# Residual ReLU linear layer over x, its sequence mean and conditioning vector

A Trainium2 kernel in Tile, and a series of changes to it. Each change is traced through the code, then its result is given.

The kernel computes x + relu([x, mean(x), cond, cond] · W + b) for 4 rows of 1024 × 512, as 32 output tiles of 128 positions. Each tile of x is transposed, by TensorE for units 0 to 2 and by VectorE in 32 × 32 blocks for the rest, then split into an F32R part in `his` and a remainder in `los`; three matmuls per 128-wide slice of the contraction accumulate hi·hi, lo·hi and hi·lo in one of five `ps_o` banks (the last tile is cut into two halves, each in a bank of its own). ScalarE's accumulator output collects the column sums in `sums`, from which `to{r}`, `m{r}.{j}` and `pb{r}` build one broadcast bias per row that also carries b and the conditioning term. Tiles leave PSUM through `parks`, or for the last four directly, are rectified, added to x in place and stored. The string `ORDER` fixes the sequence in which tasks are issued, and dependencies between accesses to the same tile or bank are recorded in that sequence.

## The reference

~~~python
import numpy as np
import jax
import jax.numpy as jnp
def _softmax(x, axis=-1):
    return jax.nn.softmax(x, axis=axis)
def _gelu(x):
    return jax.nn.gelu(x, approximate=True)
def _silu(x):
    return jax.nn.silu(x)
def _sigmoid(x):
    return jax.nn.sigmoid(x)
def _layernorm(x, axis=-1, eps=1e-05):
    m = jnp.mean(x, axis=axis, keepdims=True)
    v = jnp.var(x, axis=axis, keepdims=True)
    return (x - m) / jnp.sqrt(v + eps)
def _scatter_add(tgt, idx, src, axis=0):
    return tgt.at[idx].add(src)
def _segment_sum(src, seg, n):
    return jax.ops.segment_sum(src, seg, n)
kernel_name = 'mk_cond_resid_d1_seqx_r2_4806c4'
def setup_inputs(seed: int=0):
    np.random.seed(seed)
    _w = jnp.asarray
    def _rec_inputs():
        import jax
        import jax.numpy as jnp
        _rk = jax.random.key(seed)
        x = 0.000341 + 1 * jax.random.normal(jax.random.fold_in(_rk, 1), (4, 1024, 512), jnp.float32)
        _lenS = 1024 - jax.random.randint(jax.random.fold_in(_rk, 7), (4,), 0, max(1, 1024 // 4) + 1, jnp.int32)
        _lenS2 = 1024 - jax.random.randint(jax.random.fold_in(_rk, 8), (4,), 0, max(1, 1024 // 4) + 1, jnp.int32)
        cond_512 = -0.003599 + 1.01223 * jax.random.normal(jax.random.fold_in(_rk, 11), (4, 256), jnp.float32)
        return (x, cond_512)
    x, cond_512 = _rec_inputs()
    def _L0_cond_setup():
        import jax, jax.numpy as jnp
        import numpy as np
        B, L, D = (8, 1024, 512)
        key = jax.random.key(seed)
        k0, k1, k2, k3 = jax.random.split(key, 4)
        hidden0 = jax.random.normal(k0, (B, D // 2), dtype=jnp.float32)
        hidden1 = jax.random.normal(k1, (B, D // 2), dtype=jnp.float32)
        x = jax.random.normal(k2, (B, L, D), dtype=jnp.float32)
        W = jax.random.normal(k3, (3 * D, D), dtype=jnp.float32) * (1.0 / np.sqrt(3 * D))
        b = jnp.zeros((D,), dtype=jnp.float32)
        return {'hidden0': hidden0, 'hidden1': hidden1, 'x': x, 'W': W, 'b': b}
    _L0_cond_all = _L0_cond_setup()
    _L0_cond_in = {k: v for k, v in _L0_cond_all.items() if k in ('W', 'b')}
    del _L0_cond_all
    return {'x': x, 'cond_512': cond_512, 'L0_cond_W': _L0_cond_in['W'], 'L0_cond_b': _L0_cond_in['b']}
def reference(x, cond_512, L0_cond_W, L0_cond_b):
    import jax
    import jax.numpy as jnp
    def _L0_cond_ref(hidden0, hidden1, x, W, b):
        import jax, jax.numpy as jnp
        import numpy as np
        B, L, D = (8, 1024, 512)
        hidden = jnp.concatenate([hidden0, hidden1], axis=-1)
        x_mean = jnp.mean(x, axis=1, keepdims=True)
        ones_L = jnp.ones((1, L, 1), dtype=x.dtype)
        fused = jnp.concatenate([x, x_mean * ones_L, hidden[:, None, :] * ones_L], axis=-1)
        relation = jax.nn.relu(jnp.einsum('bld,do->blo', fused, W) + b)
        return relation
    x = x + _L0_cond_ref(cond_512, cond_512, x, L0_cond_W, L0_cond_b)
    return x
_drawn_inputs = setup_inputs
def setup_inputs(seed=0):
    import zlib
    import numpy as np
    out = dict(_drawn_inputs(seed))
    spreads = {'L0_cond_b': (0.0, 0.1)}
    factors = {}
    for name, (base, spread) in spreads.items():
        noise = np.random.default_rng([zlib.crc32(name.encode()), seed]).standard_normal(out[name].shape)
        drawn = base * np.exp(spread * noise) if base else spread * noise
        out[name] = jnp.asarray(drawn.astype(out[name].dtype))
    for name, factor in factors.items():
        out[name] = (out[name] * factor).astype(out[name].dtype)
    return out
~~~

## The kernel

This version passes the check below.

~~~python
from contextlib import ExitStack
import concourse.bass as bass
import concourse.tile as tile
from concourse import mybir
from concourse._compat import with_exitstack
from concourse.masks import make_identity
F32 = mybir.dt.float32
F32R = mybir.dt.float32r
BF16 = mybir.dt.bfloat16
AF = mybir.ActivationFunctionType
ALU = mybir.AluOpType
AX = mybir.AxisListType
PSUM = bass.MemoryType.PSUM
WAYS = "KKKKKKKKKKKKBBBBBBBBBBBBBBBBIIII"
ORDER = """
W0@a fill W1@a X0.0 X0.1 W2 fill relu fill W3 fill X0.2 fill Z3.1 fill y0.0@d y0.1@a y0.2@p fill T0.0 T0.1 Z3.2 h0.0
T0.2 T0.3 fill wh0r@d h0.1 wh0l@d p0.0.0 wl0r@p l0.0@d h0.2 wl0l@p y1.0@d y1.1@a p0.0.1 h0.3 l0.1@d T1.0 T1.1 T1.2
T1.3 l0.2@d l0.3@d h1.0 p0.0.2 l1.0@d h1.1 p1.0.0 Z3.3 h1.2 p1.0.2 wh1@d h1.3 p1.0.1 Z3.0 p0.1.0 wl1@p wh2@a l1.1@d
p1.1.0 p0.1.1 l1.2@d wh3@a p1.1.1 p0.2.0 wl2@p l1.3@d p1.2.0 p0.2.1 wl3@d C p1.2.1 p0.1.2 p1.1.2 V p0.3.0 B p1.3.0
p0.3.1 p1.3.1 y3.0@d y2.0@a p0.2.2 p1.2.2 T2.2 T2.0 T2.3 T2.1 h2.2 l2.2@d h2.0 p0.3.2 l2.0@d p1.3.2 h2.3 l2.3@d h2.1
l2.1@d Z4.0 Z4.2 Z4.3 p3.2 p2.0 Z4.1 p2.3 p2.2 T3.0 p3.1 T3.3 h3.0 T3.1 p3.0 h3.3 l3.0@d p2.1 h3.1 l3.3@p t3 p3.3 T3.2
M1 K2@d l3.1@p M0 K1@a p4.0 t2 M2 h3.2 ac0@p p6.0 M3 l3.2@d K0@a p4.3 Z5.2 t0 K3@d p5.3 t1 Z5.3 ac1@d g0.0 p7.2 p6.2
d0.0 Z5.0 g0.1 p5.2 d0.1 g1.0 p5.0 Z5.1 T4.1 T4.3 p5.1 d1.0 T4.2 p6.3 K5@a Z6.0 T4.0 as0 p4.2 to0 g1.1 p7.3 Z6.3 h4.1
m0.0 p6.1 g2.0 l4.1@p m0.1 p4.1 Z6.2 h4.2 m0.2 p7.1 K4@a m0.3 h4.3 p7.0 Z6.1 K6@a p8.1 l4.3@p l4.2@d h4.0 X4.1 p10.1
f0 Z7.2 d1.1 p9.1 fa0 Z7.1 p10.3 l4.0@d vh0 d2.0 p8.2 g2.1 vl0 Z7.0 p11.2 K7@a T5.3 d2.1 p11.3 T5.2 h5.3 Z7.3 p8.0
T5.0 l5.3@p T5.1 pb0 p10.0 bc0@a h5.0 p10.2 b1@p h5.1 X1.1 l5.0@d p9.3 X2.0 h5.2 b2@d p9.0 as1 Z8.2 to1 p9.2 r1@a
l5.1@p l5.2@d p12.3 r2@a X1.0 m1.0 K9@a p8.3 Z8.0 F1@p T6.3 p11.0 T6.1 h6.3 p12.2 b0@p m1.1 h6.1 p12.0 T6.2 K8@a p12.1
b3@p g3.0 T6.0 p11.1 K10@a m1.2 Z9.3 h6.2 d3.0 p13.1 Z8.3 m1.3 h6.0 p14.0 Z8.1 l6.0@d f1 b4@p p13.3 r0@a l6.2@d p14.1
r3@a T7.2 l6.3@p p15.0 fa1 Z9.2 p13.0 T7.0 vh1 F2@p p15.1 K11@a vl1 X5.0 p13.2 F0@d Z9.0 b6@p p15.2 S1 T7.3 pb1 X5.1
l6.1@p p14.3 bc1@a as2 p14.2 K13 F3@p r6@a p16.0 K12 h7.3 p15.3 K14 h7.2 l7.3@p T7.1 p17.0 b5@d h7.1 p19.3 b9@p h7.0
p17.3 r4@a l7.0@d p19.2 to2 g3.1 l7.2@d F4@p p16.2 r5@a m2.0 p18.3 K15 b8@p S4 p18.2 Z9.1 m2.1 p16.3 X3.1 d3.1 m2.2
p19.0 m2.3 p18.1 F5@p T8.0 p16.1 f2 fa2 p20.3 b11@p S5 T8.3 S2 p17.2 vh2 X3.0 h8.0 vl2 p17.1 F6@p X2.1 h8.3 S3 T8.2
p19.1 l7.1@d b7@p S6 p20.0 X4.0 pb2 S0 p18.0 bc2@a l8.3@p X7.0 h8.2 p20.2 K17 r7@a p20.1 K16 as3 F7@p p22.2 T8.1
l8.0@d p21.3 h8.1 T9.0 S7 r8@a p21.1 l8.1@p X6.1 K19 r11@a p22.1 r9@a l8.2@d b10@p p22.0 r14@a K18 p21.2 r13@a T9.1
h9.0 p24.2 F13@p T9.2 h9.1 p24.1 T9.3 h9.2 F8@p F9@d p21.0 r15@a p24.0 r10@a F11@p S8 K20 h9.3 p22.3 S13 K21 r17@a
p23.1 X6.0 to3 r21@a p23.0 F10@p m3.0 r18@a p23.3 r20@a m3.1 p26.1 l9.3@p m3.2 p25.0 K22 F21@p p23.2 m3.3 r22@a p26.2
F15@p f3 S21 p24.3 S11 r12@a fa3 p27.3 S10 F17@p K23 S15 vh3 p25.1 S9 r16@a vl3 p25.2 r19@a F16@p r23@a p26.0 l9.0@d
p25.3 F19@p S16 pb3 X7.1 p26.3 bc3@a S17 F12@p P28 p27.1 K25 p27.2 l9.2@d P30 F18@p p28.2 F14@d r25@a p30.2 l9.1@p K26
p28.0 S14 S18 F25@d P31l p27.0 S19 F23@p r26@a p30.0 K24 S25 p31.2l F26@p S23 K27 p31.0l r24@a S12 p31.1l P29 p31.3l
F20@p p30.3 P31r F31l F22@d S31l p29.1 S26 p28.1 S20 r27@d S22 p29.0 F24@d F27@p p28.3 p29.3 F28 S24 p30.1 S27 S28
p29.2 F30 p31.1r F29 S30 p31.0r p31.3r S29 p31.2r F31r S31r
""".split()
@with_exitstack
def kernel_body(
    ctx: ExitStack,
    tc: tile.TileContext,
    x: bass.AP,
    cond: bass.AP,
    W: bass.AP,
    b: bass.AP,
    out: bass.AP,
):
    nc = tc.nc
    B, L, D = x.shape
    H = cond.shape[1]
    P, Q, NQ = 128, 32, 4
    J = D // P
    KH = H // P
    NK = L // P
    NT = B * NK
    LAST = NT - 1
    HALF = D // 2
    S_BUFS, O_BANKS, Z_BUFS, X_SLOTS, PARKS = 14, 5, 3, 6, 12
    E = 4
    UNITS = [(0, 1), (1, 1), (2, 2)] + [(t, 4) for t in range(4, NT, 4)]
    BY_PE = (0, 1, 2)
    Y_PARTS = {0: [(0, 1), (1, 1), (2, 2)], 1: [(0, 2), (2, 2)]}
    X_SLOT = [2, 3, 4, 5, 0, 1, 2, 3]
    X_PARTS = {0: [(0, 1), (1, 1), (2, 2)]}
    W_SLOT, COND_SLOT = 0, 1
    big = ctx.enter_context(tc.tile_pool(name="big", bufs=1))
    banks = ctx.enter_context(tc.tile_pool(name="banks", bufs=1, space=PSUM))
    ctx.enter_context(tc.manual_schedule())
    def sb(name, shape, dtype=F32):
        return big.tile(shape, dtype, name=name)
    xs = [sb(f"x{i}", [P, 4, D]) for i in range(X_SLOTS)]
    zs = [sb(f"z{i}", [P, 4 * NQ, P]) for i in range(Z_BUFS)]
    w_hi = sb("w_hi", [P, J, D], F32R)
    w_lo = sb("w_lo", [P, J, D], F32R)
    w_mean = sb("w_mean", [P, J, D])
    his = [sb(f"hi{i}", [P, D], F32R) for i in range(S_BUFS)]
    los = [sb(f"lo{i}", [P, D], F32R) for i in range(S_BUFS)]
    parks = [sb(f"o{i}", [P, D]) for i in range(PARKS)]
    biases = [sb(f"bias{r}", [P, D]) for r in range(B)]
    wc = sb("wc", [P, KH, D])
    turned = [sb(f"xT{i}", [P, D]) for i in range(2)]
    terms = [sb(f"term{i}", [P, D]) for i in range(2)]
    conds = [sb(f"cond{i}", [P, D]) for i in range(2)]
    fold = sb("fold", [P // 2, D])
    v_acc = sb("v_acc", [P, D], F32R)
    b_sb = sb("b_sb", [P, D])
    c_sb = biases[B - 1][:Q, :H]
    ones = sb("ones", [P, P], F32R)
    warm = sb("warm", [P, P], BF16)
    cT = sb("cT", [P, KH, Q])
    sums = sb("sums", [P, B, J, 4])
    tot = sb("tot", [P, B, J])
    pre = sb("pre", [P, J, 2])
    one = sb("one", [P, 1])
    ident = terms[1][:, :P]
    ps_o = [banks.tile([P, D], F32, name=f"po{i}") for i in range(O_BANKS)]
    ps_x = [banks.tile([P, D], F32, name=f"px{i}") for i in range(2)]
    acc = banks.tile([P, D], F32, name="acc")
    nc_of = {"d": nc.vector, "a": nc.scalar, "p": nc.gpsimd}
    xv = x.rearrange("r (k p) d -> r p k d", p=P)
    ov = out.rearrange("r (k p) d -> r p k d", p=P)
    zv = x.rearrange("r (n t) (i d) -> r i t n d", t=Q, i=NQ)
    Wv = W.rearrange("(s q j e) o -> s j q e o", s=3, j=J, e=E)
    nc.vector.memset(warm, 0.0)
    nc.vector.memset(one, 1.0)
    nc.vector.memset(c_sb, 0.0)
    nc.vector.memset(sums, 0.0)
    make_identity(nc, ident)
    nc.gpsimd.memset(b_sb, 0.0)
    nc.gpsimd.memset(ones.bitcast(F32), 1.0)
    def fill():
        nc.tensor.matmul(
            ps_o[2], lhsT=warm, rhs=warm.rearrange("p (o d) -> p o d", o=1).to_broadcast([P, 4, P]),
            start=True, stop=True,
        )
    tasks = {}
    def task(name):
        def put(f):
            assert name not in tasks, name
            tasks[name] = f
        return put
    def dma(e, **kw):
        (nc.scalar if e == "a" else nc.sync).dma_start(**kw)
    def x_tile(t):
        return xs[X_SLOT[t // 4]][:, t % 4, :]
    unit_of = [u for u, (_, n) in enumerate(UNITS) for _ in range(n)]
    row_units = [[u for u, (t, _) in enumerate(UNITS) if t // NK == r] for r in range(B)]
    place, used = {}, 0
    for u, (t0, n) in enumerate(UNITS):
        for j in range(J):
            place[u, j] = (used + j * n // 4) % S_BUFS, j * n % 4 * P
        used += n
    def z_of(u):
        return (u - len(BY_PE)) % Z_BUFS
    @task("relu")
    def _(e):
        nc.scalar.activation(one, one, AF.Relu)
    for u, (t0, n) in enumerate(UNITS):
        r, k0 = divmod(t0, NK)
        if u in BY_PE:
            continue
        z = zs[z_of(u)]
        for i in range(NQ):
            @task(f"Z{u}.{i}")
            def _(e, z=z, r=r, i=i, k0=k0, n=n):
                dma(e, out=z[i * Q : (i + 1) * Q, : n * NQ], in_=zv[r, i, :, k0 * NQ : (k0 + n) * NQ, :])
    for j in range(J):
        @task(f"W{j}")
        def _(e, j=j):
            dma(e, out=xs[W_SLOT][:, j], in_=Wv[0, j])
        @task(f"M{j}")
        def _(e, j=j):
            dma(e, out=w_mean[:, j], in_=Wv[1, j])
    @task("V")
    def _(e):
        dma(
            e, out=xs[COND_SLOT].rearrange("p (s k) o -> p s k o", s=2),
            in_=W[2 * D : 3 * D].rearrange("(s p k) o -> p s k o", p=P, k=KH),
        )
    @task("C")
    def _(e):
        dma(e, out=c_sb[:B], in_=cond)
    @task("B")
    def _(e):
        dma(e, out=b_sb[0:1, :], in_=b.rearrange("(o d) -> o d", o=1))
    for g in range(NT // 4):
        for h, (i, n) in enumerate(X_PARTS.get(g, [(0, 2), (2, 2)])):
            @task(f"X{g}.{h}")
            def _(e, g=g, i=i, n=n):
                r, k = divmod(4 * g + i, NK)
                dma(e, out=xs[X_SLOT[g]][:, i : i + n], in_=xv[r, :, k : k + n, :])
    for j in range(J):
        for h, d in (("", slice(0, D)), ("l", slice(0, HALF)), ("r", slice(HALF, D))):
            @task(f"wh{j}{h}")
            def _(e, j=j, d=d):
                src, dst = xs[W_SLOT][:, j, d], w_hi[:, j, d]
                if e == "a":
                    nc.scalar.activation(dst, src, AF.Copy)
                else:
                    nc_of[e].tensor_copy(dst, src)
            @task(f"wl{j}{h}")
            def _(e, j=j, d=d):
                nc_of[e].tensor_tensor(w_lo[:, j, d], xs[W_SLOT][:, j, d], w_hi[:, j, d].bitcast(F32), ALU.subtract)
    def gathered(t):
        return parks[PARKS - 1 - t]
    for t in range(sum(UNITS[u][1] for u in BY_PE)):
        for h, (j0, n) in enumerate(Y_PARTS.get(t, [(0, J)])):
            @task(f"y{t}.{h}")
            def _(e, t=t, j0=j0, n=n):
                dst = gathered(t).rearrange("p (j a e) -> p j a e", j=J, e=E)[:, j0 : j0 + n]
                src = x_tile(t).rearrange("p (a j e) -> p j a e", j=J, e=E)[:, j0 : j0 + n]
                if e == "a":
                    nc.scalar.activation(dst, src, AF.Copy)
                else:
                    nc_of[e].tensor_copy(dst, src)
    for u, (t0, n) in enumerate(UNITS):
        r = t0 // NK
        s = row_units[r].index(u)
        for j in range(J):
            buf, col = place[u, j]
            m = n * P
            if u == 0:
                xT = ((ps_x[0], ps_x[1], ps_o[4], ps_o[4])[j])[:, j % 2 * m : (j % 2 + 1) * m]
            elif u == 1:
                xT = (acc, ps_o[3], ps_x[0], ps_x[1])[j][:, :m]
            elif u == 2:
                xT = (ps_x[0], acc, ps_x[1], ps_o[4])[j][:, :m]
            else:
                xT = (turned if j % 2 else ps_x)[j // 2]
            @task(f"T{u}.{j}")
            def _(e, u=u, j=j, t0=t0, n=n, xT=xT):
                if u in BY_PE:
                    for i in range(n):
                        v = gathered(t0 + i)[:, j * P : (j + 1) * P]
                        nc.tensor.transpose(xT[:, i * P : (i + 1) * P], v, ident)
                    return
                nc.vector.transpose(
                    xT.rearrange("p (n q e) -> p n q e", q=Q // E, e=E),
                    zs[z_of(u)][:, : n * NQ].rearrange("p n (q j e) -> p n j q e", j=J, e=E)[:, :, j],
                )
            @task(f"h{u}.{j}")
            def _(e, r=r, j=j, s=s, xT=xT, buf=buf, col=col, m=m):
                nc.scalar.activation(
                    his[buf][:, col : col + m], xT, AF.Copy, accum_out=sums[:, r, j, s : s + 1]
                )
            @task(f"l{u}.{j}")
            def _(e, xT=xT, buf=buf, col=col, m=m):
                nc_of[e].tensor_tensor(
                    los[buf][:, col : col + m], xT, his[buf][:, col : col + m].bitcast(F32), ALU.subtract
                )
    for q in range(NQ):
        @task(f"t{q}")
        def _(e, q=q):
            nc.vector.transpose(
                cT[q * Q : (q + 1) * Q],
                c_sb.rearrange("r (q a k) -> r q k a", q=NQ, k=KH)[:, q],
            )
    for k in range(KH):
        @task(f"ac{k}")
        def _(e, k=k):
            nc_of[e].tensor_tensor(wc[:, k], xs[COND_SLOT][:, k], xs[COND_SLOT][:, KH + k], ALU.add)
    for r in range(B):
        for k in range(KH):
            @task(f"g{r}.{k}")
            def _(e, r=r, k=k):
                nc.scalar.activation(terms[k], wc[:, k], AF.Copy, scale=cT[:, k, r : r + 1])
            @task(f"d{r}.{k}")
            def _(e, r=r, k=k):
                nc.gpsimd.tensor_tensor(conds[r % 2], conds[r % 2] if k else b_sb, terms[k], ALU.add)
        @task(f"to{r}")
        def _(e, r=r, n=len(row_units[r])):
            add, v = nc.gpsimd.tensor_tensor, sums[:, r]
            if n == 4:
                add(pre, v[:, :, :2], v[:, :, 2:], ALU.add)
                v = pre
            add(tot[:, r], v[:, :, 0], v[:, :, 1], ALU.add)
            nc.gpsimd.tensor_scalar(tot[:, r], tot[:, r], 1.0 / L, None, ALU.mult)
        @task(f"as{r}")
        def _(e, r=r):
            nc.scalar.activation(acc, conds[r % 2], AF.Copy)
        for j in range(J):
            @task(f"m{r}.{j}")
            def _(e, r=r, j=j):
                nc.vector.scalar_tensor_tensor(
                    acc, w_mean[:, j, :], tot[:, r, j : j + 1], acc, ALU.mult, ALU.add
                )
        low, high = slice(0, P // 2), slice(P // 2, P)
        @task(f"f{r}")
        def _(e, low=low, high=high):
            nc.scalar.activation(fold, acc[high], AF.Copy)
        @task(f"fa{r}")
        def _(e, low=low):
            nc.vector.tensor_tensor(acc[low], acc[low], fold, ALU.add)
        @task(f"vh{r}")
        def _(e, low=low):
            nc.scalar.activation(v_acc[low], acc[low], AF.Copy)
        @task(f"vl{r}")
        def _(e, low=low, high=high):
            nc.vector.tensor_tensor(v_acc[high], acc[low], v_acc[low].bitcast(F32), ALU.subtract)
        @task(f"pb{r}")
        def _(e):
            nc.tensor.matmul(acc, lhsT=ones, rhs=v_acc, start=True, stop=True)
        @task(f"bc{r}")
        def _(e, r=r):
            nc.scalar.activation(biases[r], acc, AF.Copy)
    done = []
    def bank(t, h=0):
        return ps_o[(t + h) % O_BANKS]
    def product(t, j, n, h=None):
        u = unit_of[t]
        buf, col = place[u, j]
        a = (his, los, his)[n][buf]
        col += (t - UNITS[u][0]) * P
        m = (w_hi, w_hi, w_lo)[n][:, j]
        v = bank(t, h or 0)
        if h is not None:
            m, v = m[:, h * HALF : (h + 1) * HALF], v[:, :HALF]
        key = (t, h)
        nc.tensor.matmul(
            v, lhsT=a[:, col : col + P], rhs=m, start=WAYS[t] != "I" and key not in done,
            stop=done.count(key) == 3 * J - 1, skip_group_check=True,
        )
        done.append(key)
    for t in range(NT):
        for j in range(J):
            for n in range(3):
                @task(f"p{t}.{j}.{n}")
                def _(e, t=t, j=j, n=n):
                    product(t, j, n)
            @task(f"p{t}.{j}")
            def _(e, t=t, j=j):
                for n in range(3):
                    product(t, j, n)
            for h in range(2):
                @task(f"p{t}.{j}{'lr'[h]}")
                def _(e, t=t, j=j, h=h):
                    for n in range(3):
                        product(t, j, n, h)
    park_of = {t: i % PARKS for i, t in enumerate(t for t in range(NT) if WAYS[t] != "I")}
    for t in range(NT):
        r, k = divmod(t, NK)
        if t == LAST:
            for h in range(2):
                d = slice(h * HALF, (h + 1) * HALF)
                @task(f"P{t}{'lr'[h]}")
                def _(e, t=t, r=r, h=h, d=d):
                    nc.scalar.activation(bank(t, h)[:, :HALF], biases[r][:, d], AF.Copy)
                @task(f"F{t}{'lr'[h]}")
                def _(e, t=t, h=h, d=d):
                    nc.vector.scalar_tensor_tensor(
                        x_tile(t)[:, d], bank(t, h)[:, :HALF], 0.0, x_tile(t)[:, d], ALU.max, ALU.add
                    )
                @task(f"S{t}{'lr'[h]}")
                def _(e, t=t, r=r, k=k, d=d):
                    dma(e, out=ov[r, :, k, d], in_=x_tile(t)[:, d])
            continue
        @task(f"S{t}")
        def _(e, t=t, r=r, k=k):
            dma(e, out=ov[r, :, k, :], in_=x_tile(t))
        if WAYS[t] == "I":
            @task(f"P{t}")
            def _(e, t=t, r=r):
                nc.scalar.activation(bank(t), biases[r], AF.Copy)
            @task(f"F{t}")
            def _(e, t=t):
                nc.vector.scalar_tensor_tensor(x_tile(t), bank(t), 0.0, x_tile(t), ALU.max, ALU.add)
            continue
        o = parks[park_of[t]]
        if WAYS[t] == "K":
            @task(f"K{t}")
            def _(e, t=t, o=o):
                if e == "d":
                    nc.vector.tensor_copy(o, bank(t))
                else:
                    nc.scalar.activation(o, bank(t), AF.Copy)
            @task(f"b{t}")
            def _(e, o=o, r=r):
                nc_of[e].tensor_tensor(o, o, biases[r], ALU.add)
        else:
            @task(f"K{t}")
            def _(e, t=t, o=o, r=r):
                nc.vector.tensor_tensor(o, bank(t), biases[r], ALU.add)
        @task(f"r{t}")
        def _(e, o=o):
            if e == "d":
                nc.vector.tensor_scalar(o, o, 0.0, None, ALU.max)
            else:
                nc.scalar.activation(o, o, AF.Relu)
        @task(f"F{t}")
        def _(e, t=t, o=o):
            if e == "g":
                nc.vector.scalar_tensor_tensor(x_tile(t), o, 0.0, x_tile(t), ALU.max, ALU.add)
            else:
                nc_of[e].tensor_tensor(x_tile(t), o, x_tile(t), ALU.add)
    for name in ORDER:
        if name == "fill":
            fill()
            continue
        name, _, engine = name.partition("@")
        tasks.pop(name)(engine)
_INS = ["x", "cond_512", "L0_cond_W", "L0_cond_b"]
_OUTS = [((4, 1024, 512), "float32")]
def kernel(**inputs):
    import numpy as _np
    import concourse.bacc as _bacc
    import concourse.tile as _tile
    from concourse import mybir as _mybir
    from concourse.bass_utils import run_bass_kernel_spmd as _run
    nc = _bacc.Bacc("TRN2", target_bir_lowering=False, num_devices=1)
    arrays, args = {}, []
    for name in _INS:
        a = _np.ascontiguousarray(inputs[name])
        arrays[f"in_{name}_dram"] = a
        args.append(nc.dram_tensor(f"in_{name}_dram", a.shape, _mybir.dt.from_np(a.dtype), kind="ExternalInput").ap())
    for i, (shape, dtype) in enumerate(_OUTS):
        dt = _mybir.dt.from_np(_np.dtype(dtype))
        args.append(nc.dram_tensor(f"out_{i}_dram", shape, dt, kind="ExternalOutput").ap())
    with _tile.TileContext(nc) as tc:
        kernel_body(tc, *args)
    r = _run(nc, [arrays], core_ids=[0])
    return r.results[0]["out_0_dram"]
~~~

## The check

Each version is built for the chip and then run in the instruction-level simulator with its race detector on. The run must end, and the outputs must be finite and agree with the reference within bounds. A version can fail by a data race (a PSUM bank conflict among them), a semaphore race, a deadlock, NaN or inf, wrong values, a read of memory that it has not written, or a refusal by the build. The simulator fills memory that was never written with NaN and refuses most reads of bytes that still belong to an earlier tile. Tile gives a tile its slot at its first write; tiles of one tag take their slots in the order in which the code first writes them, while other ready work may be reordered; a deadlock over slots is found when the kernel is built.

## Change 1, to the kernel above

~~~diff
--- before.py
+++ after.py
@@ -7,6 +7,7 @@
 F32 = mybir.dt.float32
 F32R = mybir.dt.float32r
 BF16 = mybir.dt.bfloat16
+U32 = mybir.dt.uint32
 AF = mybir.ActivationFunctionType
 ALU = mybir.AluOpType
 AX = mybir.AxisListType
@@ -14,16 +15,16 @@
 WAYS = "KKKKKKKKKKKKBBBBBBBBBBBBBBBBIIII"
 ORDER = """
 W0@a fill W1@a X0.0 X0.1 W2 fill relu fill W3 fill X0.2 fill Z3.1 fill y0.0@d y0.1@a y0.2@p fill T0.0 T0.1 Z3.2 h0.0
-T0.2 T0.3 fill wh0r@d h0.1 wh0l@d p0.0.0 wl0r@p l0.0@d h0.2 wl0l@p y1.0@d y1.1@a p0.0.1 h0.3 l0.1@d T1.0 T1.1 T1.2
-T1.3 l0.2@d l0.3@d h1.0 p0.0.2 l1.0@d h1.1 p1.0.0 Z3.3 h1.2 p1.0.2 wh1@d h1.3 p1.0.1 Z3.0 p0.1.0 wl1@p wh2@a l1.1@d
-p1.1.0 p0.1.1 l1.2@d wh3@a p1.1.1 p0.2.0 wl2@p l1.3@d p1.2.0 p0.2.1 wl3@d C p1.2.1 p0.1.2 p1.1.2 V p0.3.0 B p1.3.0
-p0.3.1 p1.3.1 y3.0@d y2.0@a p0.2.2 p1.2.2 T2.2 T2.0 T2.3 T2.1 h2.2 l2.2@d h2.0 p0.3.2 l2.0@d p1.3.2 h2.3 l2.3@d h2.1
-l2.1@d Z4.0 Z4.2 Z4.3 p3.2 p2.0 Z4.1 p2.3 p2.2 T3.0 p3.1 T3.3 h3.0 T3.1 p3.0 h3.3 l3.0@d p2.1 h3.1 l3.3@p t3 p3.3 T3.2
-M1 K2@d l3.1@p M0 K1@a p4.0 t2 M2 h3.2 ac0@p p6.0 M3 l3.2@d K0@a p4.3 Z5.2 t0 K3@d p5.3 t1 Z5.3 ac1@d g0.0 p7.2 p6.2
-d0.0 Z5.0 g0.1 p5.2 d0.1 g1.0 p5.0 Z5.1 T4.1 T4.3 p5.1 d1.0 T4.2 p6.3 K5@a Z6.0 T4.0 as0 p4.2 to0 g1.1 p7.3 Z6.3 h4.1
-m0.0 p6.1 g2.0 l4.1@p m0.1 p4.1 Z6.2 h4.2 m0.2 p7.1 K4@a m0.3 h4.3 p7.0 Z6.1 K6@a p8.1 l4.3@p l4.2@d h4.0 X4.1 p10.1
-f0 Z7.2 d1.1 p9.1 fa0 Z7.1 p10.3 l4.0@d vh0 d2.0 p8.2 g2.1 vl0 Z7.0 p11.2 K7@a T5.3 d2.1 p11.3 T5.2 h5.3 Z7.3 p8.0
-T5.0 l5.3@p T5.1 pb0 p10.0 bc0@a h5.0 p10.2 b1@p h5.1 X1.1 l5.0@d p9.3 X2.0 h5.2 b2@d p9.0 as1 Z8.2 to1 p9.2 r1@a
+T0.2 T0.3 wt0@d h0.1 p0.0.0 l0.0@d h0.2 fill wl0l@p y1.0@d y1.1@a p0.0.1 wl0r@d h0.3 T1.0 l0.1@d fill T1.1 T1.2 T1.3
+p0.0.2 h1.0 l0.2@d h1.1 l0.3@d p1.0.0 Z3.3 h1.2 l1.0@d p1.0.2 h1.3 wt1@d p1.0.1 Z3.0 p0.1.0 wl1@p p0.1.1 l1.1@d p1.1.0
+wt2@d p0.2.0 p1.1.1 wl2@p p0.2.1 l1.2@d p1.2.0 l1.3@d p1.2.1 wt3@d C p0.1.2 p1.1.2 wl3@d p0.3.0 V p0.3.1 p1.3.0 B
+p1.3.1 y2.0@d y2.1@a p0.2.2 y3.0@d y3.1@a p1.2.2 T2.0 T2.1 p0.3.2 p1.3.2 h2.0 T2.2 T2.3 h2.1 l2.0@d l2.1@d h2.2 l2.2@d
+h2.3 l2.3@d Z4.0 Z4.2 Z4.3 p3.2 p2.0 Z4.1 p2.3 p2.2 T3.0 p3.1 T3.3 h3.0 T3.1 p3.0 h3.3 l3.0@d p2.1 h3.1 l3.3@p t3 p3.3
+T3.2 M1 K2@d l3.1@p M0 K1@a p4.0 t2 M2 h3.2 ac0@p p6.0 M3 l3.2@d K0@a p4.3 Z5.2 t0 K3@d p5.3 t1 Z5.3 ac1@d g0.0 p7.2
+p6.2 d0.0 Z5.0 g0.1 p5.2 d0.1 g1.0 p5.0 Z5.1 T4.1 T4.3 p5.1 d1.0 T4.2 p6.3 K5@a Z6.0 T4.0 as0 p4.2 to0 g1.1 p7.3 Z6.3
+h4.1 m0.0 p6.1 g2.0 l4.1@p m0.1 p4.1 Z6.2 h4.2 m0.2 p7.1 K4@a m0.3 h4.3 p7.0 Z6.1 K6@a p8.1 l4.3@p l4.2@d h4.0 X4.1
+p10.1 f0 Z7.2 d1.1 p9.1 fa0 Z7.1 p10.3 l4.0@d vh0 d2.0 p8.2 g2.1 vl0 Z7.0 p11.2 K7@a T5.3 d2.1 p11.3 T5.2 h5.3 Z7.3
+p8.0 T5.0 l5.3@p T5.1 pb0 p10.0 bc0@a h5.0 p10.2 b1@p h5.1 X1.1 l5.0@d p9.3 X2.0 h5.2 b2@d p9.0 as1 Z8.2 to1 p9.2 r1@a
 l5.1@p l5.2@d p12.3 r2@a X1.0 m1.0 K9@a p8.3 Z8.0 F1@p T6.3 p11.0 T6.1 h6.3 p12.2 b0@p m1.1 h6.1 p12.0 T6.2 K8@a p12.1
 b3@p g3.0 T6.0 p11.1 K10@a m1.2 Z9.3 h6.2 d3.0 p13.1 Z8.3 m1.3 h6.0 p14.0 Z8.1 l6.0@d f1 b4@p p13.3 r0@a l6.2@d p14.1
 r3@a T7.2 l6.3@p p15.0 fa1 Z9.2 p13.0 T7.0 vh1 F2@p p15.1 K11@a vl1 X5.0 p13.2 F0@d Z9.0 b6@p p15.2 S1 T7.3 pb1 X5.1
@@ -34,7 +35,7 @@
 l8.0@d p21.3 h8.1 T9.0 S7 r8@a p21.1 l8.1@p X6.1 K19 r11@a p22.1 r9@a l8.2@d b10@p p22.0 r14@a K18 p21.2 r13@a T9.1
 h9.0 p24.2 F13@p T9.2 h9.1 p24.1 T9.3 h9.2 F8@p F9@d p21.0 r15@a p24.0 r10@a F11@p S8 K20 h9.3 p22.3 S13 K21 r17@a
 p23.1 X6.0 to3 r21@a p23.0 F10@p m3.0 r18@a p23.3 r20@a m3.1 p26.1 l9.3@p m3.2 p25.0 K22 F21@p p23.2 m3.3 r22@a p26.2
-F15@p f3 S21 p24.3 S11 r12@a fa3 p27.3 S10 F17@p K23 S15 vh3 p25.1 S9 r16@a vl3 p25.2 r19@a F16@p r23@a p26.0 l9.0@d
+F15@p f3 S21 p24.3 S11 r12@a fa3 p27.3 S10 F17@p K23 S15 vh3 p25.1 S9 r16@a vl3 p25.2 r19@a F16@p r23@d p26.0 l9.0@d
 p25.3 F19@p S16 pb3 X7.1 p26.3 bc3@a S17 F12@p P28 p27.1 K25 p27.2 l9.2@d P30 F18@p p28.2 F14@d r25@a p30.2 l9.1@p K26
 p28.0 S14 S18 F25@d P31l p27.0 S19 F23@p r26@a p30.0 K24 S25 p31.2l F26@p S23 K27 p31.0l r24@a S12 p31.1l P29 p31.3l
 F20@p p30.3 P31r F31l F22@d S31l p29.1 S26 p28.1 S20 r27@d S22 p29.0 F24@d F27@p p28.3 p29.3 F28 S24 p30.1 S27 S28
@@ -64,7 +65,7 @@
     E = 4
     UNITS = [(0, 1), (1, 1), (2, 2)] + [(t, 4) for t in range(4, NT, 4)]
     BY_PE = (0, 1, 2)
-    Y_PARTS = {0: [(0, 1), (1, 1), (2, 2)], 1: [(0, 2), (2, 2)]}
+    Y_PARTS = {0: [(0, 1), (1, 1), (2, 2)], 1: [(0, 2), (2, 2)], 2: [(0, 2), (2, 2)], 3: [(0, 2), (2, 2)]}
     X_SLOT = [2, 3, 4, 5, 0, 1, 2, 3]
     X_PARTS = {0: [(0, 1), (1, 1), (2, 2)]}
     W_SLOT, COND_SLOT = 0, 1
@@ -152,7 +153,7 @@
     for j in range(J):
         @task(f"W{j}")
         def _(e, j=j):
-            dma(e, out=xs[W_SLOT][:, j], in_=Wv[0, j])
+            dma(e, out=w_hi[:, j], in_=Wv[0, j].bitcast(F32R))
         @task(f"M{j}")
         def _(e, j=j):
             dma(e, out=w_mean[:, j], in_=Wv[1, j])
@@ -176,16 +177,14 @@
                 dma(e, out=xs[X_SLOT[g]][:, i : i + n], in_=xv[r, :, k : k + n, :])
     for j in range(J):
         for h, d in (("", slice(0, D)), ("l", slice(0, HALF)), ("r", slice(HALF, D))):
-            @task(f"wh{j}{h}")
+            @task(f"wt{j}{h}")
             def _(e, j=j, d=d):
-                src, dst = xs[W_SLOT][:, j, d], w_hi[:, j, d]
-                if e == "a":
-                    nc.scalar.activation(dst, src, AF.Copy)
-                else:
-                    nc_of[e].tensor_copy(dst, src)
+                nc.vector.tensor_scalar(
+                    xs[W_SLOT][:, j, d].bitcast(U32), w_hi[:, j, d].bitcast(U32), 0xFFFFF000, None, ALU.bitwise_and
+                )
             @task(f"wl{j}{h}")
             def _(e, j=j, d=d):
-                nc_of[e].tensor_tensor(w_lo[:, j, d], xs[W_SLOT][:, j, d], w_hi[:, j, d].bitcast(F32), ALU.subtract)
+                nc_of[e].tensor_tensor(w_lo[:, j, d], w_hi[:, j, d].bitcast(F32), xs[W_SLOT][:, j, d], ALU.subtract)
     def gathered(t):
         return parks[PARKS - 1 - t]
     for t in range(sum(UNITS[u][1] for u in BY_PE)):
@@ -207,9 +206,9 @@
             if u == 0:
                 xT = ((ps_x[0], ps_x[1], ps_o[4], ps_o[4])[j])[:, j % 2 * m : (j % 2 + 1) * m]
             elif u == 1:
-                xT = (acc, ps_o[3], ps_x[0], ps_x[1])[j][:, :m]
+                xT = (acc, ps_o[3])[j // 2][:, j % 2 * m : (j % 2 + 1) * m]
             elif u == 2:
-                xT = (ps_x[0], acc, ps_x[1], ps_o[4])[j][:, :m]
+                xT = ps_x[j // 2][:, j % 2 * m : (j % 2 + 1) * m]
             else:
                 xT = (turned if j % 2 else ps_x)[j // 2]
             @task(f"T{u}.{j}")
~~~

The change loads W straight into w_hi, masks it into xs[W_SLOT], subtracts to get w_lo, pairs the transposes of units 1 and 2 in shared banks, and edits ORDER. Two things are to be checked: whether the matmuls use w_hi at exactly the value the 0xFFFFF000 mask leaves in xs[W_SLOT], and whether each transpose in acc, ps_o[3] and ps_x is read before its columns are rewritten.

`product` takes its moving operand from `(w_hi, w_hi, w_lo)[n][:, j]`, so n = 0 and n = 1 read w_hi. `wt{j}` writes W with its low 12 bits cleared into xs[W_SLOT], and `wl{j}` subtracts that copy from w_hi. The matmuls therefore read the loaded words, and everything here rests on the load that fills w_hi.

Unit 1 has m = 128 and takes columns 0:128 and 128:256 of acc and of ps_o[3]; unit 2 has m = 256 and takes both halves of each ps_x. l1.1 precedes as0, l1.3 precedes p3.2, l0.0 and l0.1 precede T2.0, and l2.1 and l2.3 precede T3.0, so the transposes hold.

The load is `dma(e, out=w_hi[:, j], in_=Wv[0, j].bitcast(F32R))`, with w_hi declared F32R. The Trainium skill, "DMA: Bandwidth & Descriptors", states that a float32r source is read as float32, so a float32r destination always casts, and that only GpSimd may issue a casting DMA. The helper picks `(nc.scalar if e == "a" else nc.sync)`. `W0@a` opens ORDER and goes to nc.scalar, so the build refuses the very first task.

Verdict: the build refuses it.

Result: the version was refused by the build.

~~~text
ValueError: only gpsimd can initiate dmas that cast (dtypes that differ, or float32r to float32r), but attempted to cast in_=AP(tensor=DRamTensorHandle(name='in_L0_cond_W_dram', shape=VecI64([1536, 512]), dtype=dt.float32r, base_partition=0, manual_sbuf_range=None, manual_base_name=None, donated_from=None), offset=0, ap=[[8192, 32], [512, 4], [1, 512]], const_val=None, runtime_checks=(), dep_tracking_offset=None) to out=AP(tensor=Tile(name='w_hi_72', shape=VecI64([128, 4, 512]), dtype=dt.float32r, base_partition=0, manual_sbuf_range=None, manual_base_name=None, donated_from=None), offset=0, ap=[[2048, 128], [1, 512]], const_val=None, runtime_checks=(), dep_tracking_offset=None)
  line 403, in kernel: kernel_body(tc, *args)
  line 384, in kernel_body: tasks.pop(name)(engine)
[cut]
~~~

## Change 2, to the kernel above

~~~diff
--- before.py
+++ after.py
@@ -207,9 +207,9 @@
             if u == 0:
                 xT = ((ps_x[0], ps_x[1], ps_o[4], ps_o[4])[j])[:, j % 2 * m : (j % 2 + 1) * m]
             elif u == 1:
-                xT = (acc, ps_o[3], ps_x[0], ps_x[1])[j][:, :m]
+                xT = (acc, ps_o[3])[j // 2][:, j % 2 * m : (j % 2 + 1) * m]
             elif u == 2:
-                xT = (ps_x[0], acc, ps_x[1], ps_o[4])[j][:, :m]
+                xT = ps_x[j // 2][:, j % 2 * m : (j % 2 + 1) * m]
             else:
                 xT = (turned if j % 2 else ps_x)[j // 2]
             @task(f"T{u}.{j}")
@@ -296,7 +296,7 @@
         buf, col = place[u, j]
         a = (his, los, his)[n][buf]
         col += (t - UNITS[u][0]) * P
-        m = (w_hi, w_hi, w_lo)[n][:, j]
+        m = (w_hi.bitcast(F32R), w_hi.bitcast(F32R), w_lo)[n][:, j]
         v = bank(t, h or 0)
         if h is not None:
             m, v = m[:, h * HALF : (h + 1) * HALF], v[:, :HALF]
~~~

The change places the four transposes of unit 1 in acc and ps_o[3] and those of unit 2 in ps_x, two per bank, and reads w_hi in product through a bitcast to F32R. Two things are to be checked: whether paired transposes occupy disjoint columns that h and l read before any later write, and whether w_hi.bitcast(F32R) yields the same elements, dtype and dependencies as w_hi.

Unit 1 has m = 128: j = 0 and 1 take acc columns 0:128 and 128:256, and j = 2 and 3 take the same ranges of ps_o[3]. Unit 2 has m = 256: j = 0 and 1 fill ps_x[0] columns 0:256 and 256:512, and j = 2 and 3 fill ps_x[1], within a bank's 512. The Trainium skill, "PSUM — Partial Sum Buffer", says that a first_mm write clears written-bits and not data, so a second transpose leaves the first one's values in place. In ORDER l1.1 precedes as0, l1.3 precedes p3.2, l0.0 and l0.1 precede T2.2, and l2.1, the last read of unit 2, precedes T3.0. Every range is read before it is rewritten. The T, h and l accesses that now share a bank are recorded against each other in ORDER's sequence, as those of T0.2 and T0.3 in ps_o[4] already are.

w_hi is `sb("w_hi", [P, J, D], F32R)`, so the bitcast goes from a 4-byte type to itself. The shape stays [128, 4, 512], and `[:, j]` picks the same 512 columns. The view belongs to the same tile, so wh0r and wh0l still come before p0.0.0, and wh1 before p0.1.0.

Verdict: it passes the check.

Result: the version passed the check.

## Change 3, to the kernel above

~~~diff
--- before.py
+++ after.py
@@ -34,7 +34,7 @@
 l8.0@d p21.3 h8.1 T9.0 S7 r8@a p21.1 l8.1@p X6.1 K19 r11@a p22.1 r9@a l8.2@d b10@p p22.0 r14@a K18 p21.2 r13@a T9.1
 h9.0 p24.2 F13@p T9.2 h9.1 p24.1 T9.3 h9.2 F8@p F9@d p21.0 r15@a p24.0 r10@a F11@p S8 K20 h9.3 p22.3 S13 K21 r17@a
 p23.1 X6.0 to3 r21@a p23.0 F10@p m3.0 r18@a p23.3 r20@a m3.1 p26.1 l9.3@p m3.2 p25.0 K22 F21@p p23.2 m3.3 r22@a p26.2
-F15@p f3 S21 p24.3 S11 r12@a fa3 p27.3 S10 F17@p K23 S15 vh3 p25.1 S9 r16@a vl3 p25.2 r19@a F16@p r23@a p26.0 l9.0@d
+F15@p f3 S21 p24.3 S11 r12@a fa3 p27.3 S10 F17@p K23 S15 vh3 p25.1 S9 r16@a vl3 p25.2 r19@a F16@p r23@d p26.0 l9.0@d
 p25.3 F19@p S16 pb3 X7.1 p26.3 bc3@a S17 F12@p P28 p27.1 K25 p27.2 l9.2@d P30 F18@p p28.2 F14@d r25@a p30.2 l9.1@p K26
 p28.0 S14 S18 F25@d P31l p27.0 S19 F23@p r26@a p30.0 K24 S25 p31.2l F26@p S23 K27 p31.0l r24@a S12 p31.1l P29 p31.3l
 F20@p p30.3 P31r F31l F22@d S31l p29.1 S26 p28.1 S20 r27@d S22 p29.0 F24@d F27@p p28.3 p29.3 F28 S24 p30.1 S27 S28
~~~

The change moves the relu of output tile 23, r23, from the scalar engine to the vector engine at the same position in ORDER. Two things are to be checked: whether r23 still runs after K23 and before F23 on the same parks buffer, and whether the vector queue with r23 inserted there waits on nothing that is queued behind it.

`WAYS[23]` is "B", so K23 is `nc.vector.tensor_tensor(o, bank(t), biases[r], ALU.add)`, with o = parks[23 % 12] = parks[11]. ORDER lists K23, then r23@d, then F23@p two rows on, which reads o on GpSimd. With e == "d" the task takes `nc.vector.tensor_scalar(o, o, 0.0, None, ALU.max)`, which gives the same values as Relu, in place with matching input and output positions. K23 and r23 now share an engine; both access the tile o, so Tile records r23's dependency on K23 in ORDER's sequence and adds the wait for it. F11@p, the previous reader of parks[11], precedes K23. The buffer passes K23, r23, F23 in that order.

On the vector queue r23 sits after vl3 and before l9.0@d, and its only input comes from K23. vl3 waits for vh3 on ScalarE, which waits for fa3 on VectorE, and both stand earlier in ORDER than r23. Every wait points back to an earlier entry, so inserting r23 closes no circle.

Verdict: it passes the check.

Result: the version passed the check.
